# A change to a kernel

A Trainium2 kernel in raw Bass. Each change is traced through the code before it is run; then its result is given, and at the end why.

## The inputs

From the reference program:

~~~python
kernel_name = 'mk_hybrid_d1_jaxref_r8_5c95a9'
~~~

The reference program's inputs, by name, type and shape:

~~~text
L0_attn_a_x: float32 [8, 512, 128]
L0_attn_a_W_q: float32 [128, 128]
L0_attn_a_b_q: float32 [128]
L0_attn_a_W_k: float32 [128, 128]
L0_attn_a_b_k: float32 [128]
L0_attn_a_W_v: float32 [128, 128]
L0_attn_a_b_v: float32 [128]
L0_attn_a_W_o: float32 [128, 128]
L0_attn_a_b_o: float32 [128]
L0_attn_b_W_dq: float32 [64, 128]
L0_attn_b_W_uq: float32 [128, 64]
L0_attn_b_W_dkv: float32 [64, 128]
L0_attn_b_W_uk: float32 [128, 64]
L0_attn_b_W_uv: float32 [128, 64]
L0_attn_b_W_o: float32 [128, 128]
L0_ffn_scale: float32 [128]
L0_ffn_centroids: float32 [8, 128]
L0_ffn_up_w: float32 [8, 128, 512]
L0_ffn_down_w: float32 [8, 256, 128]
~~~

## The kernel

This version passes the check below. Parts that the changes do not touch are left out, as marked.

~~~python
from contextlib import ExitStack
import concourse.bass as bass
from concourse import mybir
F32, BF16, I32 = mybir.dt.float32, mybir.dt.bfloat16, mybir.dt.int32
ALU = mybir.AluOpType
ACT = mybir.ActivationFunctionType
AX = mybir.AxisListType
P = 128
LN_EPS = 1e-5
RMS_EPS = 1e-6
MASKED = -1e30
STACK = 48
# ... lines 13 to 16 left out
def hybrid_layers(nc, x_in, Wq, bq, Wk, bk, Wv, bv, Wo, bo, Wdq, Wuq, Wdkv, Wuk, Wuv, Wob, ffn_scale,
                  centroids, up_w, down_w, out):
    B, S, C = x_in.shape
    NT = S // P
    TILES = B * NT
    H = 16
    DH = C // H
    NJ = H // 2
    QUADS = H // 4
    SCALE = float(DH) ** -0.5
    L = Wdq.shape[0]
    E = centroids.shape[0]
    F = down_w.shape[1]
    FC = F // P
    SLOTS = (TILES * P + E * (P - 1)) // P
    GROUP = 3
# ... lines 33 to 35 left out
    with ExitStack() as ctx:
        def sb(name, shape, dt=F32):
            return ctx.enter_context(nc.sbuf_tensor(name, shape, dt))
        def psum(name, shape, dt=F32):
            return ctx.enter_context(nc.psum_tensor(name, shape, dt))
        def sem(name):
            return ctx.enter_context(nc.semaphore(name))
# ... lines 43 to 68 left out
        qf = sb("qf", [P, S])
        kf = sb("kf", [P, S])
        q_rest = sb("q_rest", [P, S])
        k_rest = sb("k_rest", [P, S])
        q3 = sb("q3", [P, 3, S], BF16)
        k3 = sb("k3", [P, 3, S], BF16)
        q_stack = sb("q_stack", [P, 2, NJ, S], BF16)
        k_stack = sb("k_stack", [P, 2, NJ, S], BF16)
# ... lines 77 to 94 left out
        o_T = sb("o_T", [P, 2, S])
        recip = sb("recip", [P, NT, 4])
        attn = sb("attn", [P, NT, C])
        attnT = sb("attnT", [P, S])
# ... lines 99 to 102 left out
        centT = sb("centT", [P, E])
        cent_m2T = sb("cent_m2T", [P, E])
# ... lines 105 to 110 stand in the diff
        tile_no = sb("tile_no", [P, TILES])
        token_no = sb("token_no", [P, 1])
        unused_row = sb("unused_row", [P, SLOTS])
# ... lines 114 to 117 left out
        farther = sb("farther", [P, TILES, E])
        candidate = sb("candidate", [P, TILES, E])
# ... lines 120 to 126 stand in the diff
        slots_i = sb("slots_i", [P, 2, E], I32)
        slots_of = sb("slots_of", [P, E])
# ... lines 129 to 134 left out
        token_of = sb("token_of", [P, SLOTS])
        unused = sb("unused", [P, SLOTS])
        partition_of = sb("partition_of", [P, SLOTS])
# ... lines 138 to 140 left out
        slot_hot = q_stack[:, 1].rearrange("p j s -> p (j s)")[:, 0:TILES * 3 * SLOTS].rearrange(
            "p (t n s) -> p t n s", n=3, s=SLOTS)
        slot_past = sb("slot_past", [1, SLOTS, E])
        slot_f = sb("slot_f", [1, SLOTS])
        slot_expert = sb("slot_expert", [1, SLOTS], I32)
        rows = sb("rows", [P, 2, GROUP, C])
# ... lines 147 to 155 left out
        s_ps = [psum(f"s_ps{i}", [P, S]) for i in range(3)]
# ... lines 157 to 164 left out
        bias_ready = sem("bias_ready")
        consts_ready = sem("consts_ready")
        pool_step = sem("pool_step")
        ones_ready = sem("ones_ready")
# ... lines 169 to 183 left out
        xT_ready = sem("xT_ready")
# ... lines 185 to 187 left out
        qf_ready = sem("qf_ready")
        kf_ready = sem("kf_ready")
        v_ready = sem("v_ready")
        q3_ready = sem("q3_ready")
        k3_ready = sem("k3_ready")
        q3_saved = sem("q3_saved")
# ... lines 194 to 199 stand in the diff
        maxT_full = sem("maxT_full")
        maxT_ready = sem("maxT_ready")
# ... lines 202 to 222 left out
        place_ready = sem("place_ready")
# ... lines 224 to 227 left out
        setup_step = sem("setup_step")
# ... lines 229 to 234 stand in the diff
        x_saved = sem("x_saved")
# ... lines 236 to 249 left out
        N_LOADS, N_LATE_LOADS = 6, 12
# ... lines 251 to 259 stand in the diff
        def run_slots(eng, layer, slot):
            b0 = layer * B
            for n in range(QUADS + 1):
                slot(b0 + n // QUADS, n // QUADS % 2, b0 // 2, n % QUADS)
            with eng.Fori(b0 // 2, b0 // 2 + B // 2 - 1) as i:
# ... lines 265 to 268 left out
            for n in range(QUADS * (B - 1) + 1, QUADS * (B + 1) + 1):
                slot(b0 + n // QUADS, n // QUADS % 2, b0 // 2 + n // QUADS // 2, n % QUADS)
# ... lines 271 to 278 left out
        def _(sp):
            def load(dst, src, loaded=loaded):
                sp.dma_start(dst, src).then_inc(loaded, 16)
# ... lines 282 to 304 left out
            def place_max(g, p, q):
                sp.wait_ge(max_parts_ready, 4 * g + q + 1)
                for half in range(2):
                    for part in range(MROWS):
                        row = half * 64 + STACK + part
                        dst = q_stack[row:row + 1, p, 2 * q:2 * q + 2, :]
# ... lines 311 to 317 stand in the diff
                    r = slice(64 * half, 64 * half + 64)
                    for slot, n, part, part_step in runs:
                        src = (parts[r, part:part + n, :] if part_step else
                               parts[r, part, :].unsqueeze(1).broadcast_to([64, n, S]))
                        sp.dma_start(rows[half, slot:slot + n].rearrange("s r t -> r s t"), src).then_inc(saved, 16)
# ... lines 323 to 325 left out
                save_rows(g, k3_ready, k3, k_rows, K_RUNS, k3_saved)
# ... lines 327 to 332 stand in the diff
                    for half in range(2):
                        sp.dma_start(stack[half * 64:half * 64 + STACK, p, 4 * pair:4 * pair + 4, :],
                                     rows[half].rearrange("s (d j) t -> (s d) j t", j=NJ)[:, 4 * pair:4 * pair + 4, :]
                                     ).then_inc(stacked[p][pair], 16)
            def save_x(ffn):
                for b in range(B):
                    sp.wait_ge(xs_ready, ffn * B + b + 1)
                    sp.dma_start(x_rows[b * S:(b + 1) * S, :].rearrange("(t p) c -> p t c", p=P),
                                 x_routed[:, b * NT:(b + 1) * NT, :]).then_inc(x_saved, 16)
            def load_y(ffn):
                for k in range(2):
                    sp.wait_ge(y_saved[k], 16 * GROUP * GROUPS_OF[k] * (ffn + 1))
# ... lines 345 to 348 left out
            for layer in range(2):
                if layer == 1:
                    sp.wait_ge(stacked[1][1], 64 * (B // 2))
# ... lines 352 to 355 left out
                def slot(g, p, h, q):
                    g1, p1, q1 = earlier(g, p, h, q, 1)
                    if q == 2 and within(g + 1, layer):
                        sp.wait_ge(stacked[p][1], 64 * (h + 1))
                        sp.sem_inc(sp_waited, 1)
# ... lines 361 to 364 left out
                    if q >= 2 and within(g + 1, layer):
                        if not (isinstance(g, int) and g == layer * B):
                            sp.wait_ge(st_full, 40 * g - 20 if q == 2 else 40 * g)
                            sp.sem_inc(sp_waited, 1)
# ... lines 369 to 372 left out
            with sp.Fori(0, B) as i:
                sp.wait_ge(y_added, B + i + 1)
                sp.dma_start(out[i].rearrange("(t p) c -> p t c", p=P),
                             x_sb[:, bass.ds(i * NT, NT), :]).then_inc(stored, 16)
            sp.wait_ge(stored, 16 * B)
        @block.gpsimd
        def _(pool):
            def settle():
                pool.sem_inc(pool_waited, 1)
            def step(ins, n):
                ins.then_inc(pool_step, 1)
# ... lines 384 to 389 stand in the diff
            pool.tensor_copy(ident_bf[:], ident[:]).then_inc(consts_ready, 1)
            step(pool.memset(mask2[:], 0.0), 3)
            pool.affine_select(out=mask2[:], in_=mask2[:], compare_op=ALU.is_ge, fill=MASKED, base=0,
                               pattern=[[0, 2], [-1, P]], channel_multiplier=1).then_inc(consts_ready, 1)
            step(pool.memset(mask2T[:], 0.0), 4)
            pool.affine_select(out=mask2T[:], in_=mask2T[:], compare_op=ALU.is_ge, fill=MASKED, base=0,
# ... lines 396 to 402 stand in the diff
                                                   (tile_no, [[1, TILES]], 0, 0), (token_no, [[0, 1]], 1, 1),
                                                   (unused_row, [[P, SLOTS]], TILES * P + 1, 1)):
                pool.iota(numbers[:], pattern=pattern, base=base, channel_multiplier=step_p,
                          allow_small_or_imprecise_dtypes=True).then_inc(setup_step, 1)
            pool.memset(counts[:], 0.0).then_inc(setup_step, 1)
            pool.memset(slots_f[:], 0.0).then_inc(setup_step, 1)
            pool.wait_ge(setup_step, 9)
# ... lines 410 to 415 stand in the diff
            pool.memset(credit[:, 1:2], 0.0).then_inc(q3_ready, 1)
            pool.memset(credit[:, 8:9], 0.0).then_inc(rstd_ready, 1)
            STEP0 = 4
            STEPS = 2 + 4
            def attention_root(layer, part):
                tiles = slice(0, NT) if part == 0 else slice(NT, TILES)
                n = 2 * layer + part + 1
                pool.wait_ge(att_mean_ready, n)
                pool.tensor_scalar(att_var_eps[:, tiles], att_mean_var[:, tiles, 1], LN_EPS, None,
                                   ALU.add).then_inc(att_root_step, 1)
# ... lines 426 to 428 left out
            def split_queries(g, base):
                pool.wait_ge(qf_ready, g + 1)
                settle()
                step(pool.tensor_tensor(out=q_rest[:], in0=qf[:], in1=q3[:, 0, :], op=ALU.subtract), base + 1)
                step(pool.tensor_copy(q3[:, 1, :], q_rest[:]), base + 2)
                pool.tensor_tensor(out=q3[:, 2, :], in0=q_rest[:], in1=q3[:, 1, :],
                                   op=ALU.subtract).then_inc(q3_ready, 1)
            def split_max(g, base, q):
# ... lines 437 to 439 left out
                pool.tensor_tensor(out=max_parts[:, q, 1, :], in0=neg_maxT[:, q, :],
                                   in1=max_parts[:, q, 0, :], op=ALU.subtract).then_inc(max_parts_ready, 1)
            def ffn_root(g, ffn):
                n = [6 * g]
                def next_reads(ins):
                    ins.then_inc(ffn_pool_step, 1)
                    n[0] = n[0] + 1
                    pool.wait_ge(ffn_pool_step, n[0])
                    settle()
                tiles = bass.ds((g - ffn * B) * NT, NT)
                half = minus_half[:, 0:NT]
                pool.wait_ge(mean_ready, g + 1)
                settle()
                next_reads(pool.tensor_scalar(rms[:, 0, :], batch_mean_var[:, :, 1], LN_EPS, None, ALU.add))
                next_reads(pool.tensor_tensor(out=rms[:, 1, :], in0=rms[:, 0, :], in1=half, op=ALU.pow))
                next_reads(pool.tensor_tensor(out=rms[:, 2, :], in0=batch_mean_var[:, :, 1], in1=rms[:, 1, :],
                                              op=ALU.mult))
                next_reads(pool.tensor_tensor(out=rms[:, 3, :], in0=rms[:, 2, :], in1=rms[:, 1, :], op=ALU.mult))
                next_reads(pool.tensor_scalar(rms[:, 4, :], rms[:, 3, :], RMS_EPS, None, ALU.add))
                next_reads(pool.tensor_tensor(out=rms[:, 5, :], in0=rms[:, 4, :], in1=half, op=ALU.pow))
# ... lines 460 to 465 stand in the diff
                    if w >= 2:
                        pool.wait_ge(rowsT_full, w0 + w - 1)
                    for j in range(GROUP):
                        n = GROUP * w + j
                        pool.indirect_dma_start(rows[:, w % 2, j, :], None, x_rows,
                                                bass.IndirectOffsetOnAxis(ap=read_row[:, n:n + 1], axis=0)
                                                ).then_inc(rows_loaded[w % 2], 16)
                def send(w):
                    pool.wait_ge(y_copied, w0 + w + 1)
                    for j in range(GROUP):
                        n = GROUP * w + j
                        pool.indirect_dma_start(y_rows, bass.IndirectOffsetOnAxis(ap=write_row[:, n:n + 1], axis=0),
# ... lines 478 to 486 left out
                        send(w - 1)
# ... lines 488 to 498 stand in the diff
                        else:
                            n = base + q - 1 + (2 if q >= 2 and within(g + 1, layer) else 0)
                        split_max(g1, n, q1)
                    if q == 1 and within(g + 1, layer):
                        split_queries(g + 1, base + 1)
# ... lines 504 to 509 stand in the diff
                return [(k, NT - 1, 0)]
# ... lines 511 to 520 left out
        def _(pe):
            def mm(o, l, r, start=True, stop=True, **kw):
                return pe.matmul(o, l, r, start=start, stop=stop, skip_group_check=True, **kw)
            pe.wait_ge(consts_ready, 7)
            mm(s_ps[0][:, 0:P], ident_bf[:], ident_bf[:]).then_inc(xT_full, 1)
            mm(s_ps[1][:, 0:P], ident_bf[:], ident_bf[:]).then_inc(pv_done, PT_BUFS)
            mm(s_ps[2][:, 0:P], ident_bf[:], ident_bf[:]).then_inc(oTT_full, OT_BUFS)
# ... lines 528 to 532 left out
            def fold():
# ... lines 534 to 538 left out
                mm(a_ps[:, 0:C], w_dq[:], w_uqT[:]).then_inc(fold_done, 1)
                mm(d_ps[:, 0:C], w_uqT[:], w_dq[:]).then_inc(fold_done, 1)
                pe.wait_ge(fold_copied, 4)
                mm(a_ps[:L, 0:C], w_uk[:], qeffT[:]).then_inc(fold_done, 1)
                mm(d_ps[:L, 0:C], w_uv[:], w_obT[:]).then_inc(fold_done, 1)
                pe.wait_ge(fold_copied, 6)
                mm(a_ps[:, 0:C], w_dkv[:], keffT[:]).then_inc(fold_done, 1)
                mm(d_ps[:, 0:C], w_dkv[:], veff[:]).then_inc(fold_done, 1)
# ... lines 547 to 549 left out
            def transpose_x(g):
                pe.wait_ge(xn_ready, g + 1)
                for t in range(NT):
# ... lines 553 to 565 stand in the diff
                        ins = mm(a_ps[:, tok(t)], ones_row[:], b_v[:, 0, :], start=False)
                ins.then_inc(v_full, 1)
            def scores(g, p, q, u):
                half, k = u % 2, u // 2
                n = 40 * g + 10 * q + u
                pe.wait_ge(s_free, S_BANKS + n if 10 * q + u == 0 else n + 1)
                ps = s_ps[(10 * q + u) % S_BANKS]
                if k < 2:
                    mm(ps[:, 3 * P:4 * P], ident_bf[:], mask2[:, 0, :], start=True, stop=False)
                elif k < 4:
                    mm(ps[:, 2 * P:4 * P], ident_bf[:], mask2[:], start=True, stop=False)
# ... lines 577 to 585 left out
            def scores_T(g, p, q, u):
                half, k = u % 2, u // 2
# ... lines 588 to 627 left out
            def transpose_attn(g):
                pe.wait_ge(attn_ready, 4 * g + 4)
                for t in range(NT):
                    ins = pe.transpose(a_ps[:, tok(t)], attn[:, t, :], ident[:, :])
                ins.then_inc(attnT_full, 1)
            def project_out(g):
                pe.wait_ge(attnT_ready, 1 + g + 1)
                for t in range(NT):
                    mm(d_ps[:, tok(t)], attnT[:, tok(t)], w_o[:], start=(t == 0), stop=False)
                    ins = mm(d_ps[:, tok(t)], ones_row[:], b_o[:], start=False)
# ... lines 638 to 647 stand in the diff
                pe.wait_ge(xs_ready, ffn * B + b + 1)
                for t in range(NT):
                    ins = pe.transpose(XT_PS[b % 2][:, tok(t)], x_routed[:, b * NT + t, :], ident[:, :])
                ins.then_inc(xsT_full, 1)
# ... lines 652 to 662 stand in the diff
                             slot_hot[:, t, 1:3, :].rearrange("p n s -> p (n s)"), start=(t == 0),
                             stop=(t == TILES - 1))
                ins.then_inc(tokens_full, 1)
            def experts(ffn):
                w0 = ffn * GROUPS
                hT_ps = (st_ps[0], st_ps[1], pv_ps)
                def transpose_rows(k, m):
                    pe.wait_ge(rows_loaded[k], 16 * GROUP * (m + 1 + GROUPS_OF[k] * ffn))
                    for j in range(GROUP):
                        ins = pe.transpose(a_ps[:, j * P:(j + 1) * P], rows[:, k, j, :], ident[:, :])
# ... lines 673 to 710 left out
                transpose_hidden(GROUPS - 1)
                down(GROUPS - 1)
# ... lines 713 to 720 stand in the diff
                def slot(g, p, h, q):
                    g1, p1, q1 = earlier(g, p, h, q, 1)
# ... lines 723 to 727 left out
                    for u in range(10):
# ... lines 729 to 736 left out
                        if q == 1 and within(g + 1, layer):
                            if u == 4:
                                pe.wait_ge(v_ready, 1 + g + 1)
                                if layer == 0 and within(g - 2, layer):
# ... lines 741 to 749 stand in the diff
                            transpose_max(g1, q1, g, q, layer)
                        if q == 0 and layer == 0 and within(g - 2, layer):
                            if u == 1:
                                pe.wait_ge(v_ready, 1 + (g if not isinstance(g, int) else min(g + 1, b0 + B)))
# ... lines 754 to 760 left out
                        if u == 6 and within(g4, layer):
# ... lines 762 to 766 left out
                                d_ps_left(g, q, layer)
# ... lines 768 to 774 stand in the diff
                route(B - 1, layer)
# ... lines 776 to 779 left out
                pe.wait_ge(place_ready, layer + 1)
# ... lines 781 to 786 stand in the diff
            act.copy(credit[0:1, 6:7], ones_row[0:1, 0:1]).then_inc(v_ready, 1)
            act.copy(credit[32:33, 4:5], ones_mat[32:33, 0:1]).then_inc(attnT_ready, 1)
            def copy_xT(g):
                act.wait_ge(xT_full, 1 + g + 1)
                act.copy(xnT[:], a_ps[:]).then_inc(xT_ready, 1)
            def scale_xT(b, ffn):
# ... lines 793 to 796 left out
                act.activation(xsT[b % 2][:], XT_PS[b % 2][:], ACT.Identity, scale=scale_col[:, 0:1])
                act.activation(xsT_sq[b % 2][:], XT_PS[b % 2][:], ACT.Square, scale=scale_col[:, 0:1]
                               ).then_inc(norm_sq_ready, 1)
            def expert_group(w):
                for j in range(GROUP):
                    act.wait_ge(up_full, GROUP * w + j + 1)
                    act.activation(gate[:, j, :], s_ps[j][:, F:2 * F], ACT.Silu).then_inc(gate_ready, 1)
            def number_partitions(ffn):
                act.wait_ge(slots_marked, ffn + 1)
                act.activation(slot_hot[:, :, 2, :], slot_hot[:, :, 0, :], ACT.Identity,
# ... lines 807 to 810 left out
                               scale=scale_col[:, 0:1]).then_inc(rowsT_ready, 1)
# ... lines 812 to 825 stand in the diff
            def copy_v(g, p):
                act.wait_ge(v_full, g + 1)
                ins = act.copy(v_ext[:, p, :, :, 0:DH], a_ps[:].rearrange("p (t h d) -> p t h d", t=NT, h=H))
# ... lines 829 to 835 left out
            def copy_oT(g, q):
# ... lines 837 to 839 left out
                act.copy(o_T[:, q % 2, :], pv_ps[:]).then_inc(oT_ready, 1)
# ... lines 841 to 849 stand in the diff
                    if within(g - 1, layer):
                        copy_oT(g - 1, q)
                    for u in range(10):
# ... lines 853 to 856 left out
                        if q == 1 and within(g + 1, layer):
# ... lines 858 to 872 stand in the diff
                number_partitions(layer)
# ... lines 874 to 880 left out
        def _(dve):
            def split_columns(dst, src):
                for half in range(2):
                    ins = dve.tensor_copy(
# ... lines 885 to 892 stand in the diff
                ins = split_columns((w_q, w_k)[n][:, 0, :], w_natural[:, n, :])
# ... lines 894 to 896 left out
            dve.tensor_copy(b_qk[:].rearrange("p n e -> p (n e)"), d_ps[:, 0:2 * E]).then_inc(bias_ready, 1)
# ... lines 898 to 928 left out
            def normalize(g, layer, tiles=range(NT)):
                if 0 in tiles:
                    dve.wait_ge(att_rstd_ready, 2 * layer + (1 if isinstance(g, int) and g == layer * B else 2))
# ... lines 932 to 938 left out
            def row_max(g, q, u):
                half, k = u % 2, u // 2
                dve.wait_ge(s_full, 40 * g + 10 * q + u + 1)
                ps = s_ps[(10 * q + u) % S_BANKS]
                out_ = neg_max[:, q, :].rearrange("p (h j t) -> p h j t", h=2, j=2)[:, half]
                if k == 4:
                    ins = dve.tensor_reduce(out_[:, :, 1], ps[:].rearrange("p (h w) -> p h w", h=2),
                                            axis=AX.X, op=ALU.max, negate=True)
                else:
                    for head, t, col in s_bank(k):
                        ins = dve.tensor_reduce(out_[:, head, t:t + 1], ps[:, col:col + (t + 1) * P],
                                                axis=AX.X, op=ALU.max, negate=True)
                ins.then_inc(s_free, 1)
# ... lines 952 to 957 stand in the diff
                dve.wait_ge(k_split_step, 2 * g + 1)
                dve.tensor_copy(k3[:, 1, :], k_rest[:]).then_inc(k_split_step, 1)
                dve.wait_ge(k_split_step, 2 * g + 2)
                dve.tensor_tensor(out=k3[:, 2, :], in0=k_rest[:], in1=k3[:, 1, :],
                                  op=ALU.subtract).then_inc(k3_ready, 1)
            def divide(g, q, layer, base):
# ... lines 964 to 967 left out
                dve.wait_ge(dve_step, base + 1)
                dve.tensor_tensor(out=attn[:, :, 32 * q:32 * q + 32].rearrange("p t (h d) -> p t h d", h=4),
                                  in0=o[:, :, :, 0:DH], in1=recip[:][:, :, :, None].broadcast_to([P, NT, 4, DH]),
                                  op=ALU.mult).then_inc(attn_ready, 1)
            CHOOSE_STEPS, PLACE_STEPS = 4, 23
            def ffn_normalize(b, ffn):
                done = ffn * B + b
                if b == 0:
                    dve.wait_ge(pv_done, PT_BUFS + QUADS * B * (ffn + 1) - 1)
# ... lines 977 to 989 left out
                dve.tensor_tensor(out=x_sb[:, b * NT:b * NT + NT, :], in0=xl[:], in1=x_sb[:, b * NT:b * NT + NT, :],
                                  op=ALU.add).then_inc(skip_added, 1)
            def choose(ffn, base):
                def next_reads(ins, n):
                    ins.then_inc(ffn_step, 1)
                    dve.wait_ge(ffn_step, base + n)
# ... lines 996 to 1008 left out
            def places(ffn, base):
                n = [base]
                def next_reads(ins):
                    ins.then_inc(ffn_step, 1)
                    n[0] += 1
                    dve.wait_ge(ffn_step, n[0])
# ... lines 1015 to 1029 left out
                while shift < E:
                    next_reads(dve.tensor_tensor(out=slots_f[:, 1 - j, E:], in0=slots_f[:, j, E:],
                                                 in1=slots_f[:, j, E - shift:2 * E - shift], op=ALU.add))
                    j, shift = 1 - j, 2 * shift
                next_reads(dve.tensor_tensor(out=base_row[:], in0=slots_f[:, j, E:], in1=slots_of[:],
                                             op=ALU.subtract))
                next_reads(dve.scalar_tensor_tensor(
                    out=place[:, 0], in0=base_row[:].unsqueeze(2).broadcast_to([P, E, TILES]), scalar=float(P),
                    in1=counts[:, k, :, PAD - 1:PAD - 1 + TILES], op0=ALU.mult, op1=ALU.add))
                next_reads(dve.tensor_tensor(out=place[:, 1], in0=s_ps[0][:, 0:E * TILES].rearrange(
                    "p (e t) -> p e t", e=E), in1=place[:, 0], op=ALU.add))
# ... lines 1041 to 1051 stand in the diff
                dve.tensor_copy(slot_of[:], place_i[:, 1])
                next_reads(dve.tensor_copy(row_of[:], place_i[:, 2]))
# ... lines 1054 to 1065 stand in the diff
                dve.wait_ge(tokens_step, 2 * ffn + 1)
                dve.scalar_tensor_tensor(out=token_of[:], in0=tile, scalar=float(P), in1=partition_of[:],
                                         op0=ALU.mult, op1=ALU.add)
                dve.scalar_tensor_tensor(out=unused[:], in0=partition_of[:], scalar=0.0, in1=unused_row[:],
                                         op0=ALU.is_equal, op1=ALU.mult).then_inc(tokens_step, 1)
                dve.wait_ge(tokens_step, 2 * ffn + 2)
                dve.tensor_scalar(read_row[:], token_of[:], -1.0, 0.0, ALU.add, ALU.max)
                dve.scalar_tensor_tensor(out=write_row[:], in0=token_of[:], scalar=-1.0, in1=unused[:],
                                         op0=ALU.add, op1=ALU.add).then_inc(tokens_ready, 1)
                assert n[0] - base == PLACE_STEPS, n[0] - base
            hT_ps = (st_ps[0], st_ps[1], pv_ps)
            def gate_hidden(w):
                for j in range(GROUP):
                    dve.wait_ge(gate_ready, GROUP * w + j + 1)
                    dve.tensor_tensor(out=hidden[:, j, :], in0=s_ps[j][:, 0:F], in1=gate[:, j, :],
                                      op=ALU.mult).then_inc(hidden_ready, 1)
# ... lines 1082 to 1107 left out
            def fold_copies():
# ... lines 1109 to 1128 left out
                dve.tensor_tensor(out=cent_sqT[:], in0=centT[:], in1=centT[:], op=ALU.mult).then_inc(fold_copied, 1)
            def add_y(b):
                dve.wait_ge(returned[b], 16)
                dve.tensor_tensor(out=x_sb[:, b * NT:(b + 1) * NT, :], in0=y_routed[:, b * NT:(b + 1) * NT, :],
                                  in1=x_sb[:, b * NT:(b + 1) * NT, :], op=ALU.add).then_inc(y_added, 1)
                dve.wait_ge(y_added, b + 1)
            def start_batch(layer, b):
                if layer == 0:
                    dve.wait_ge(loaded_x[min(b, 1)], 16 if b == 0 else 16 * (B - 1))
                else:
                    add_y(b)
                attention_means(layer, b)
# ... lines 1141 to 1149 stand in the diff
                    fold_copies()
                def slot(g, p, h, q):
                    g1, p1, q1 = earlier(g, p, h, q, 1)
                    if q == 0 and layer == 1 and within(g - 2, layer):
# ... lines 1154 to 1160 stand in the diff
                            row_max(g, q, u)
                        if u == 2 and within(g1, layer):
# ... lines 1163 to 1169 left out
                        if q == 0 and within(g - 2, layer):
                            if u == 4 and layer == 0:
                                dve.wait_ge(proj_full, g - 1)
                                dve.tensor_tensor(out=x_tile(g - 2, 0, 0, NT),
                                                  in0=d_ps[:].rearrange("p (t c) -> p t c", t=NT),
                                                  in1=x_tile(g - 2, 0, 0, NT), op=ALU.add).then_inc(x_updated, 1)
# ... lines 1176 to 1181 left out
                base = 1 + layer * (CHOOSE_STEPS + PLACE_STEPS)
# ... lines 1183 to 1185 left out
                if layer == 1:
                    for b in range(B):
                        dve.wait_ge(returned[b], 16 * 2)
                        dve.tensor_tensor(out=x_sb[:, b * NT:(b + 1) * NT, :], in0=y_routed[:, b * NT:(b + 1) * NT, :],
                                          in1=x_sb[:, b * NT:(b + 1) * NT, :], op=ALU.add).then_inc(y_added, 1)
# ... lines 1191 to 1210 left out
~~~

## The check

Each version is built for the chip and then run in the instruction-level simulator with its race detector on. The run must end, and the outputs must be finite and agree with the reference within bounds. A version can fail by a data race, a semaphore race, a deadlock, NaN or inf, wrong values, a read of memory that it has not written, or a refusal by the build. The simulator fills memory that was never written with NaN and refuses most reads of bytes that still belong to an earlier tile. The race detector takes semaphore waits and drains, with what follows from them, as order. Queue order serves between TensorE's matmuls and transposes, except in the row-tile case below; on another engine it does not order a compute instruction's write after an earlier compute instruction's read, whatever the distance. It also counts as data races, when nothing orders them, two engines on one PSUM bank and 32-partition quadrant, reads included; two matmuls from different row tiles of one tiling mode into one bank and quadrant; and two Pool instructions in which different Q7 cores both read or both write the same 16 partitions, the cores being counted from each operand's start partition. A wait on an engine's compute instruction covers its earlier compute instructions. Most reads of SBUF or PSUM bytes last written under another tensor's name are refused, padding included.

## Change 1, to the kernel above

~~~diff
--- before.py
+++ after.py
@@ -105,6 +105,8 @@
         cent_sqT = sb("cent_sqT", [P, E])
         ones_mat = sb("ones_mat", [P, P])
         before = sb("before", [P, P])
+        before_bf = sb("before_bf", [P, P], BF16)
+        ones_bf = sb("ones_bf", [P, P], BF16)
         expert_row = sb("expert_row", [P, TILES, E])
         slot_no = sb("slot_no", [P, SLOTS])
         row_no = sb("row_no", [P, P])
@@ -120,7 +122,7 @@
         chosen = sb("chosen", [P, TILES])
         xsT = (xnT, qf)
         xsT_sq = (kf, q_rest)
-        one_hot = sb("one_hot", [P, E, TILES])
+        one_hot = sb("one_hot", [P, E, TILES], BF16)
         PAD = TILES // 2
         counts = sb("counts", [P, 2, E, PAD + TILES])
         slots_f = sb("slots_f", [P, 2, 2 * E])
@@ -194,6 +196,7 @@
         k3_saved = sem("k3_saved")
         stacked = [[sem(f"stacked{i}_{pair}") for pair in range(2)] for i in range(2)]
         k_split_step = sem("k_split_step")
+        q_split_step = sem("q_split_step")
         ordered = sem("ordered")
         s_full = sem("s_full")
         s_free = sem("s_free")
@@ -229,6 +232,7 @@
         slots_marked = sem("slots_marked")
         rows_marked = sem("rows_marked")
         slots_numbered = sem("slots_numbered")
+        tiles_numbered = sem("tiles_numbered")
         tokens_full = sem("tokens_full")
         tokens_ready = sem("tokens_ready")
         tokens_step = sem("tokens_step")
@@ -251,9 +255,10 @@
         GROUPS_OF = ((GROUPS + 1) // 2, GROUPS // 2)
         XT_PS = (s_ps[0], s_ps[1])
         dist = s_ps[2][:, 0:TILES * E].rearrange("p (t e) -> p t e", e=E)
-        ROUTED_AT = {QUADS * B + 2: range(3), QUADS * B + 3: range(3, 6), QUADS * B + 4: range(6, 7)}
-        def routed_in(g, q, layer):
-            return ROUTED_AT.get(QUADS * (g - layer * B) + q, ()) if isinstance(g, int) else ()
+        NORMALIZED_AT = {QUADS * B + 2: range(3), QUADS * B + 3: range(3, 6), QUADS * B + 4: range(6, 7)}
+        TRANSPOSED_AT = {QUADS * B + 2: range(3), QUADS * B + 3: range(3, 4), QUADS * B + 4: range(4, 7)}
+        def routed_in(at, g, q, layer):
+            return at.get(QUADS * (g - layer * B) + q, ()) if isinstance(g, int) else ()
         block = ctx.enter_context(nc.Block())
         def tok(t):
             return slice(t * P, (t + 1) * P)
@@ -311,7 +316,6 @@
                         sp.dma_start(dst.rearrange("o j (t q) -> o (j t) q", q=P),
                                      max_parts[8 * half:8 * half + 8, q, part, :]
                                      ).then_inc(max_placed[q % 2], 16)
-            sp.wait_ge(ones_ready, 2)
             def save_rows(g, ready, parts, rows, runs, saved):
                 sp.wait_ge(ready, 1 + g + 1)
                 for half in range(2):
@@ -327,6 +331,8 @@
             def save_queries(g):
                 save_rows(g, q3_ready, q3, q_rows, Q_RUNS, q3_saved)
             def load_stacks(g, p, pair):
+                if isinstance(g, int) and g < 2:
+                    sp.wait_ge(ones_ready, 2 * g + 2)
                 sp.wait_ge(k3_saved, 96 * g + 96)
                 sp.wait_ge(q3_saved, 96 * g + 96)
                 for rows, stack in ((k_rows, k_stack), (q_rows, q_stack)):
@@ -384,6 +390,7 @@
                 pool.wait_ge(pool_step, n)
                 if not isinstance(n, int):
                     settle()
+            pool.memset(ones_mat[:], 1.0).then_inc(setup_step, 2)
             step(pool.memset(ident[:], 0.0), 1)
             step(pool.affine_select(out=ident[:], in_=ident[:], compare_op=ALU.not_equal, fill=1.0, base=0,
                                     pattern=[[-1, P]], channel_multiplier=1), 2)
@@ -396,7 +403,6 @@
                                pattern=[[0, 2], [1, P]], channel_multiplier=-1).then_inc(consts_ready, 1)
             pool.memset(ones_row[:], 1.0).then_inc(consts_ready, 1)
             pool.memset(minus_half[:], -0.5).then_inc(consts_ready, 1)
-            pool.memset(ones_mat[:], 1.0).then_inc(setup_step, 1)
             pool.iota(expert_row[:], pattern=[[0, TILES], [1, E]], base=0, channel_multiplier=0,
                       allow_small_or_imprecise_dtypes=True).then_inc(setup_step, 1)
             for numbers, pattern, base, step_p in ((slot_no, [[1, SLOTS]], 0, 0), (row_no, [[1, P]], 0, 0),
@@ -410,6 +416,9 @@
             pool.affine_select(out=before[:], in_=ones_mat[:], compare_op=ALU.is_gt, fill=0.0, base=0,
                                pattern=[[1, P]], channel_multiplier=-1).then_inc(setup_step, 1)
             pool.wait_ge(setup_step, 10)
+            pool.tensor_copy(before_bf[:], before[:]).then_inc(setup_step, 1)
+            pool.tensor_copy(ones_bf[:], ones_mat[:]).then_inc(setup_step, 1)
+            pool.wait_ge(setup_step, 12)
             pool.memset(v_ext[:], 0.0).then_inc(consts_ready, 1)
             pool.wait_ge(consts_ready, 6)
             pool.memset(v_ext[:, :, :, :, DH:DH + 1], 1.0).then_inc(consts_ready, 1)
@@ -460,6 +469,11 @@
                 pool.tensor_tensor(out=rstd[:, tiles], in0=rms[:, 1, :], in1=ones_mat[:, 0:NT], op=ALU.mult)
                 pool.tensor_tensor(out=both_rstd[:, tiles], in0=rms[:, 5, :], in1=rms[:, 1, :],
                                    op=ALU.mult).then_inc(rstd_ready, 1)
+            def number_tiles(ffn):
+                pool.wait_ge(slots_marked, ffn + 1)
+                pool.tensor_tensor(out=slot_hot[:, :, 1, :], in0=slot_hot[:, :, 0, :],
+                                   in1=tile_no[:].unsqueeze(2).broadcast_to([P, TILES, SLOTS]),
+                                   op=ALU.mult).then_inc(tiles_numbered, 1)
             def move_rows(ffn):
                 w0 = ffn * GROUPS
                 def fetch(w):
@@ -488,11 +502,10 @@
                 send(GROUPS - 1)
             for layer in range(2):
                 attention_root(layer, 0)
-                split_queries(layer * B, STEP0 + STEPS * layer * B)
                 attention_root(layer, 1)
                 def slot(g, p, h, q):
                     g1, p1, q1 = earlier(g, p, h, q, 1)
-                    base = STEP0 + 2 + STEPS * g
+                    base = STEP0 - 2 * layer + STEPS * g
                     if within(g1, layer):
                         if q == 0:
                             n = base - 1 if within(g, layer) else base - 1 - 2
@@ -504,6 +517,7 @@
                     if q == 0 and within(g - 2, layer):
                         ffn_root(g - 2, layer)
                 run_slots(pool, layer, slot)
+                number_tiles(layer)
                 move_rows(layer)
         def s_bank(k):
             if k < 2:
@@ -553,13 +567,13 @@
                     ins = pe.transpose(a_ps[:, tok(t)], xn[:, t, :], ident[:, :])
                 ins.then_inc(xT_full, 1)
             def project_q(g, layer):
-                pe.wait_ge(xT_ready, g + 1)
+                pe.wait_ge(kf_ready, g + 1)
                 mm(a_ps[:], w_q[:, layer, :], xnT[:]).then_inc(q_full, 1)
             def project_k(g, layer):
-                pe.wait_ge(qf_ready, g + 1)
+                pe.wait_ge(xT_ready, g + 1)
                 mm(a_ps[:], w_k[:, layer, :], xnT[:]).then_inc(k_full, 1)
             def project_v(g, layer):
-                pe.wait_ge(kf_ready, g + 1)
+                pe.wait_ge(qf_ready, g + 1)
                 for t in range(NT):
                     ins = mm(a_ps[:, tok(t)], xnT[:, tok(t)], w_v[:, layer, :], start=(t == 0), stop=(layer == 1))
                     if layer == 0:
@@ -638,10 +652,11 @@
                 ins.then_inc(proj_full, 1)
             def distances(b, ffn):
                 pe.wait_ge(norm_sq_ready, ffn * B + b + 1)
+                if b == 0:
+                    mm(dist, ones_mat[:], cent_sqT[:].unsqueeze(1).broadcast_to([P, TILES, E]), start=True, stop=False)
                 for t in range(NT):
                     o = dist[:, b * NT + t, :]
-                    mm(o, xsT[b % 2][:, tok(t)], cent_m2T[:], start=(b == 0 and t == 0), stop=False)
-                    mm(o, ones_mat[:], cent_sqT[:], start=False, stop=False)
+                    mm(o, xsT[b % 2][:, tok(t)], cent_m2T[:], start=False, stop=False)
                     ins = mm(o, xsT_sq[b % 2][:, tok(t)], ones_mat[:, 0:E], start=False)
                 ins.then_inc(dist_full, 1)
             def route(b, ffn):
@@ -652,11 +667,12 @@
                 if b > 0:
                     distances(b - 1, ffn)
             def count_tokens():
-                mm(s_ps[0][:, 0:E * TILES], before[:], one_hot[:].rearrange("p e t -> p (e t)"))
-                mm(s_ps[1][:, 0:E * TILES], ones_mat[:], one_hot[:].rearrange("p e t -> p (e t)")
+                mm(s_ps[0][:, 0:E * TILES], before_bf[:], one_hot[:].rearrange("p e t -> p (e t)"))
+                mm(s_ps[1][:, 0:E * TILES], ones_bf[:], one_hot[:].rearrange("p e t -> p (e t)")
                    ).then_inc(counts_full, 1)
             def find_tokens(ffn):
                 pe.wait_ge(slots_numbered, ffn + 1)
+                pe.wait_ge(tiles_numbered, ffn + 1)
                 pe.wait_ge(rows_marked, ffn + 1)
                 for t in range(TILES):
                     ins = mm(s_ps[0][:, 0:2 * SLOTS], row_hot[:, t, :],
@@ -713,8 +729,8 @@
             for layer in range(2):
                 b0 = layer * B
                 transpose_x(b0)
+                project_k(b0, layer)
                 project_q(b0, layer)
-                project_k(b0, layer)
                 project_v(b0, layer)
                 if layer == 0:
                     fold()
@@ -741,9 +757,9 @@
                                     pe.wait_ge(attnT_ready, g)
                                 transpose_x(g + 1)
                             if u == 6:
+                                project_k(g + 1, layer)
+                            if u == 8:
                                 project_q(g + 1, layer)
-                            if u == 8:
-                                project_k(g + 1, layer)
                         if q == 3 and u == 1 and within(g + 1, layer):
                             project_v(g + 1, layer)
                         if u == 1 and within(g1, layer):
@@ -768,7 +784,7 @@
                             transpose_o(g4, q)
                         if u in VALUES_AT and within(g3, layer):
                             weigh_values(g3, p3, q3_, VALUES_AT.index(u))
-                    for b in routed_in(g, q, layer):
+                    for b in routed_in(TRANSPOSED_AT, g, q, layer):
                         route(b, layer)
                 run_slots(pe, layer, slot)
                 pe.wait_ge(x_updated, 1 + B * (layer + 1))
@@ -781,6 +797,13 @@
                 experts(layer)
         @block.scalar
         def _(act):
+            def fill_ones(p):
+                act.wait_ge(setup_step, 2)
+                for half in range(2):
+                    rows = slice(half * 64 + 32, half * 64 + 64)
+                    act.copy(k_stack[rows, p, :, :].rearrange("r j s -> r (j s)"),
+                             ones_mat[rows, 0:1].broadcast_to([32, NJ * S])).then_inc(ones_ready, 1)
+            fill_ones(0)
             act.wait_ge(consts_ready, 7)
             act.copy(credit[0:1, 4:5], ones_row[0:1, 0:1]).then_inc(exp_done, ST_BANKS)
             act.copy(credit[0:1, 5:6], ones_row[0:1, 0:1]).then_inc(oT_ready, 1)
@@ -812,14 +835,14 @@
             def copy_q(g, layer):
                 act.wait_ge(q_full, g + 1)
                 act.wait_ge(q3_ready, g + 1)
-                if layer == 0:
-                    act.wait_ge(bias_ready, 1)
                 bias = {"bias": b_qk[:, 0, 0:1]} if layer == 0 else {}
                 act.activation(q3[:, 0, :], a_ps[:], ACT.Identity, **bias)
                 act.activation(qf[:], a_ps[:], ACT.Identity, **bias).then_inc(qf_ready, 1)
             def copy_k(g, layer):
                 act.wait_ge(k_full, g + 1)
                 act.wait_ge(k3_ready, g + 1)
+                if layer == 0:
+                    act.wait_ge(bias_ready, 1)
                 bias = {"bias": b_qk[:, 1, 0:1]} if layer == 0 else {}
                 act.activation(k3[:, 0, :], a_ps[:], ACT.Identity, **bias)
                 act.activation(kf[:], a_ps[:], ACT.Identity, **bias).then_inc(kf_ready, 1)
@@ -841,9 +864,11 @@
             for layer in range(2):
                 b0 = layer * B
                 copy_xT(b0)
+                copy_k(b0, layer)
                 copy_q(b0, layer)
-                copy_k(b0, layer)
                 copy_v(b0, 0)
+                if layer == 0:
+                    fill_ones(1)
                 def slot(g, p, h, q):
                     g2, p2, q2 = earlier(g, p, h, q, 2)
                     g3, p3, q3_ = earlier(g, p, h, q, 3)
@@ -858,15 +883,15 @@
                             if u == 5:
                                 copy_xT(g + 1)
                             if u == 7:
+                                copy_k(g + 1, layer)
+                            if u == 9:
                                 copy_q(g + 1, layer)
-                            if u == 9:
-                                copy_k(g + 1, layer)
                         if q == 3 and u == 2 and within(g + 1, layer):
                             copy_v(g + 1, 1 - p)
                         if q == 0 and u == 2 and layer == 0 and within(g - 2, layer):
                             act.wait_ge(attnT_full, g - 1)
                             act.copy(attnT[:], a_ps[:]).then_inc(attnT_ready, 1)
-                    for b in routed_in(g, q, layer):
+                    for b in routed_in(TRANSPOSED_AT, g, q, layer):
                         scale_xT(b, layer)
                 run_slots(act, layer, slot)
                 scale_xT(B - 1, layer)
@@ -885,8 +910,6 @@
                         dst[:, half * 64:half * 64 + 64].rearrange("p (d q h) -> p d q h", q=QUADS, h=2),
                         src.rearrange("p (q r h d) -> p r d q h", q=QUADS, r=2, h=2)[:, half])
                 return ins
-            for half in range(2):
-                dve.memset(k_stack[half * 64 + 32:half * 64 + 64, :, :, :], 1.0).then_inc(ones_ready, 1)
             dve.wait_ge(loaded, 16 * N_LOADS)
             for n in range(2):
                 split_columns(b_ordered[:, n, :], b_natural[:, n, :])
@@ -952,6 +975,14 @@
             def copy_maxT(g, q):
                 dve.wait_ge(maxT_full, 4 * g + q + 1)
                 dve.tensor_copy(neg_maxT[:, q, :], d_ps[0:16, 0:P]).then_inc(maxT_ready, 1)
+            def split_first_queries(layer):
+                dve.wait_ge(qf_ready, layer * B + 1)
+                dve.tensor_tensor(out=q_rest[:], in0=qf[:], in1=q3[:, 0, :], op=ALU.subtract).then_inc(q_split_step, 1)
+                dve.wait_ge(q_split_step, 2 * layer + 1)
+                dve.tensor_copy(q3[:, 1, :], q_rest[:]).then_inc(q_split_step, 1)
+                dve.wait_ge(q_split_step, 2 * layer + 2)
+                dve.tensor_tensor(out=q3[:, 2, :], in0=q_rest[:], in1=q3[:, 1, :],
+                                  op=ALU.subtract).then_inc(q3_ready, 1)
             def split_keys(g):
                 dve.wait_ge(kf_ready, g + 1)
                 dve.tensor_tensor(out=k_rest[:], in0=kf[:], in1=k3[:, 0, :], op=ALU.subtract).then_inc(k_split_step, 1)
@@ -1041,11 +1072,6 @@
                 next_reads(dve.tensor_tensor(out=place[:, 2], in0=place[:, 1], in1=one_hot[:], op=ALU.mult))
                 next_reads(dve.tensor_reduce(place_f[:], place[:, 2].rearrange("p e t -> p t e"), axis=AX.X,
                                              op=ALU.add))
-                next_reads(dve.tensor_tensor(out=slot_past[:], in0=slot_no[0:1, :].unsqueeze(2).broadcast_to([1, SLOTS, E]),
-                                             in1=slots_f[0:1, j, E:].unsqueeze(1).broadcast_to([1, SLOTS, E]),
-                                             op=ALU.is_ge))
-                next_reads(dve.tensor_reduce(slot_f[:], slot_past[:], axis=AX.X, op=ALU.add))
-                dve.tensor_scalar(slot_expert[:], slot_f[:], float(E - 1), None, ALU.min).then_inc(place_ready, 1)
                 next_reads(dve.tensor_copy(place_i[:, 0], place_f[:]))
                 dve.tensor_scalar(place_i[:, 1], place_i[:, 0], P.bit_length() - 1, None, ALU.arith_shift_right)
                 next_reads(dve.tensor_scalar(place_i[:, 2], place_i[:, 0], P - 1, None, ALU.bitwise_and))
@@ -1054,12 +1080,14 @@
                 dve.tensor_tensor(out=slot_hot[:, :, 0, :], in0=slot_no[:].unsqueeze(1).broadcast_to([P, TILES, SLOTS]),
                                   in1=slot_of[:].unsqueeze(2).broadcast_to([P, TILES, SLOTS]),
                                   op=ALU.is_equal).then_inc(slots_marked, 1)
-                dve.wait_ge(slots_marked, ffn + 1)
-                dve.tensor_tensor(out=slot_hot[:, :, 1, :], in0=slot_hot[:, :, 0, :],
-                                  in1=tile_no[:].unsqueeze(2).broadcast_to([P, TILES, SLOTS]), op=ALU.mult)
                 dve.tensor_tensor(out=row_hot, in0=row_no[:].unsqueeze(1).broadcast_to([P, TILES, P]),
                                   in1=row_of[:].unsqueeze(2).broadcast_to([P, TILES, P]),
                                   op=ALU.is_equal).then_inc(rows_marked, 1)
+                next_reads(dve.tensor_tensor(out=slot_past[:], in0=slot_no[0:1, :].unsqueeze(2).broadcast_to([1, SLOTS, E]),
+                                             in1=slots_f[0:1, j, E:].unsqueeze(1).broadcast_to([1, SLOTS, E]),
+                                             op=ALU.is_ge))
+                next_reads(dve.tensor_reduce(slot_f[:], slot_past[:], axis=AX.X, op=ALU.add))
+                dve.tensor_scalar(slot_expert[:], slot_f[:], float(E - 1), None, ALU.min).then_inc(place_ready, 1)
                 dve.wait_ge(tokens_full, ffn + 1)
                 tile, partition = s_ps[0][:, 0:SLOTS], s_ps[0][:, SLOTS:2 * SLOTS]
                 dve.tensor_copy(partition_of[:], partition).then_inc(tokens_step, 1)
@@ -1141,9 +1169,11 @@
             for layer in range(2):
                 start_batch(layer, 0)
                 normalize(layer * B, layer)
-                for b in range(1, 4):
-                    start_batch(layer, b)
+                start_batch(layer, 1)
+                start_batch(layer, 2)
                 split_keys(layer * B)
+                start_batch(layer, 3)
+                split_first_queries(layer)
                 for b in range(4, B):
                     start_batch(layer, b)
                 if layer == 0:
@@ -1154,7 +1184,7 @@
                         dve.wait_ge(attn_ready, 4 * g - 4)
                         dve.tensor_tensor(out=x_tile(g - 2, 1, 0, NT), in0=attn[:], in1=x_tile(g - 2, 1, 0, NT),
                                           op=ALU.add).then_inc(x_updated, 1)
-                    for b in routed_in(g, q, layer):
+                    for b in routed_in(NORMALIZED_AT, g, q, layer):
                         ffn_normalize(b, layer)
                     for u in range(10):
                         if within(g, layer):
~~~

### Trace

1. The hunks, in order.
- `before_bf`, `ones_bf`: two [128,128] BF16 tensors, 256 B per partition each; `one_hot` becomes BF16.
- Semaphores `q_split_step` and `tiles_numbered` are new.
- `ROUTED_AT` becomes `NORMALIZED_AT` (DVE) and `TRANSPOSED_AT` (PE, ACT).
- SP: the wait on `ones_ready` 2 moves into `load_stacks`, as `2 * g + 2` for integer g < 2.
- Pool setup: `ones_mat` memset moves first, adding 2 to `setup_step`; two copies and a wait for 12 come after the wait for 10.
- Pool: `number_tiles` is added, the layer's first `split_queries` goes, and `base` changes.
- PE and ACT: K is projected and copied before Q; the `bias_ready` wait moves to `copy_k`.
- PE: `distances` seeds the centroid term once; `count_tokens` uses BF16; `find_tokens` waits on `tiles_numbered`.
- ACT: `fill_ones(0)` and `fill_ones(1)` replace the DVE memsets.
- DVE: `split_first_queries` is added; `slot_past`, `slot_f` and `slot_expert` move later; the tile multiply goes.

2. K before Q. `project_k(g)` waits `xT_ready` g+1, `copy_k` waits `k_full` and `k3_ready` g+1, `project_q` waits `kf_ready` g+1, `copy_q` waits `q_full`, and `project_v` waits `qf_ready` g+1. Each write of `a_ps` follows the previous copy out of it. The chain is K, Q, V on both engines: in the loop PE issues at u=6 and 8, ACT at 7 and 9. `copy_k` runs first, so its `bias_ready` wait also comes before `copy_q` reads `b_qk` on the same engine. No cycle appears.

3. The Pool step base. After the identity and masks `pool_step` is 4. Layer 0, g=0, `base = 4`: at q=1 `split_max` uses n=4 and reaches 5, then `split_queries(1, 5)` waits 6 and 7; q=2 has n = 4+1+2 = 7 and reaches 8; q=3 reaches 9; at g=1, q=0, base is 10 and n=9, reaching 10. The last max of layer 0 has base 4+6B and n = 6B+1, reaching 6B+2. Layer 1 starts at 4-2+6B = 6B+2. The counts agree.

4. First queries. Does `q3_ready` have two racing writers? Pool's credit makes it 1, DVE's `split_first_queries(0)` makes it 2, and `copy_q(1)` waits `q3_ready` 2 before producing `qf_ready` 2, which Pool's split for g=1 waits on. The increments are ordered. Within the DVE helper, `q_split_step` goes 1, 2 in layer 0 and 3, 4 in layer 1; the waits `2 * layer + 1` and `+ 2` match.

5. Ones in `k_stack`. `fill_ones(p)` writes rows 32-63 and 96-127, while `load_stacks` writes rows 0-47 and 64-111, so they overlap in 32-47 and 96-111 and the load must come second. Each fill adds 2 in all: g=0 waits 2, g=1 waits 4. `run_slots` gives integer g for its first five slots, so a load for batch 1 issued from batch 0 takes the test. Partition starts 32 and 96 with 32 rows are legal. `fill_ones` reads `ones_mat` after `setup_step` 2, which only its memset's +2 can provide first. This closes at `sp.wait_ge(ones_ready, 2 * g + 2)`.

6. The `setup_step` count. Before the change the increments were `ones_mat` 1, `expert_row` 1, five iotas (`slot_no`, `row_no`, `tile_no`, `token_no`, `unused_row`), `counts` 1, `slots_f` 1: total 9, the value of `pool.wait_ge(setup_step, 9)`. The `affine_select` into `before` then made 10, the value of the next wait.
After the change: `ones_mat` 2, `expert_row` 3, iotas 4 to 8, `counts` 9, `slots_f` 10. The first wait is still 9, and is met by `counts`, one instruction short. The `affine_select` reads `ones_mat`, which 9 does cover, so that read is safe. It raises the count to 11.

7. The next wait is `pool.wait_ge(setup_step, 10)`. Does it cover `before`? Value 10 is supplied by the `slots_f` memset, issued ahead of the `affine_select`. A wait on a compute instruction covers that engine's earlier compute instructions, not a later one. So `pool.tensor_copy(before_bf[:], before[:])` is issued with nothing that waits on the completion of the write of `before`.
Could another line supply the order? Between the `affine_select` and the copy stands only that wait. No `settle`, drain or other semaphore stands there, and `settle` itself only increments `pool_waited`.
Could Pool's queue order serve? The check takes semaphore waits and drains as order and grants queue order to TensorE only. The Trainium skill's GPSIMD page also says completion gates what waits on the instruction's semaphore and does not hold back the next Pool instruction. Its specific stale-read hazard concerns different cores; here both operands start at partition 0 and each core reads its own rows. So a stale value is not shown, but the unordered read-after-write is one the detector reports.

8. The wait for 12 is likewise met by the first copy (11 to 12), leaving `ones_bf` at 13 uncovered. Other engines reach it through the later `consts_ready` increments on Pool: PE waits `consts_ready` 7, and that covers the earlier Pool copies. This does not repair step 7, whose reader is ahead of it.
Is it a semaphore race instead? All the increments come from Pool, in one order, so 10 always belongs to `slots_f`; the fault is what the wait fails to cover.

9. Routing. `number_tiles` reads `slot_hot[:, :, 0]` after `slots_marked` and writes plane 1; PE waits `tiles_numbered`. ACT writes plane 2. `place_ready` still follows `slot_expert`, and `next_reads` is still counted 23 times. `dist` is started over the whole range at b=0, so the later `start=False` products add. The BF16 matmuls have both operands BF16, and 0 and 1 are exact. The lines around PE's `place_ready` wait are partly left out; nothing printed makes a cycle.

10. Weighing. Values, slots and the reordered projections hold. One fault is certain from the counts and lies in the setup code, executed once at the start: `ones_mat` now adds 2 while the waits 9 and 10 keep their old values, so the copy of `before` is not ordered after its write. The forecast is a data race on `before` between Pool's `affine_select` and `tensor_copy`.

Verdict before the run: it fails with a data race (chance of passing: 10 in 100).

### Result

The version failed with a data race.

~~~text
RaceCondition: Single-core race (core 0)
READ(before) without proper synchronization with prior op WRITE(before) which is Pool instruction #24, but this READ is only synchronized with Pool instructions through #23.
Prior Instruction I-712 :  PL TensorScalarAffineSelect wait:S[setup_step]>=9 out=[dt.float32@before_set:[[128, 128], [1, 128]]] in=[R[Pool_zero], dt.float32@ones_mat_set:[[128, 128], [1, 128]]] base=0 pattern=[[1, 128]] channel_multiplier=-1 compare_op=AluOpType.is_gt fill_value=nan  update:S[setup_step]++1
Current Instruction I-714 :  PL TensorCopy wait:S[setup_step]>=10 out=[dt.bfloat16@before_bf_set:[[128, 128], [1, 128]]] in=[dt.float32@before_set:[[128, 128], [1, 128]]]  update:S[setup_step]++1
~~~

## Trying a fix

Steps 6 and 7 found it: instruction #24 is the `affine_select` into `before` (I-712), the reader is I-714, and its wait for 10 ends at #23, the `slots_f` memset. Step 8's uncovered `ones_bf` is the same slip; `ones_mat` must add 1.

~~~diff
--- before.py
+++ after.py
@@ -391,5 +391,5 @@
                 if not isinstance(n, int):
                     settle()
-            pool.memset(ones_mat[:], 1.0).then_inc(setup_step, 2)
+            pool.memset(ones_mat[:], 1.0).then_inc(setup_step, 1)
             step(pool.memset(ident[:], 0.0), 1)
             step(pool.affine_select(out=ident[:], in_=ident[:], compare_op=ALU.not_equal, fill=1.0, base=0,
@@ -799,5 +799,5 @@
         def _(act):
             def fill_ones(p):
-                act.wait_ge(setup_step, 2)
+                act.wait_ge(setup_step, 1)
                 for half in range(2):
                     rows = slice(half * 64 + 32, half * 64 + 64)
~~~

The count becomes 9 at `slots_f`, 10 at the `affine_select`, then 11 and 12 at the two copies, so the waits for 9, 10 and 12 each cover their last producer. `fill_ones` waits for 1, which the `ones_mat` memset supplies first. No space is added. The risk is a second fault behind this early one, in the split of the first queries, the stack fills or the moved routing lines, parts of which are left out. Chance of passing: 85 in 100.

The patched version passed the check.

The pass confirms that `ones_mat` adding 1 cures the fault by real ordering; the patched version was not run on a chip. Nothing of the change is given up. "`ones_mat` must add 1" is too strong: keeping 2 and raising the waits 9, 10 and 12 by one would also restore the order. The lowered wait in `fill_ones` was not tested alone; a wait for 2, then met by `expert_row`, would still cover `ones_mat`.

## Why change 1 failed

The rule comes from the check's text: a wait orders the compute instruction that supplies the waited value and that engine's earlier compute instructions, never a later one.

Before the change the increments summed to 9 ahead of the `affine_select` and 10 after it, so each wait covered everything issued before it.

Chip harm is unclear. Both operands start at partition 0, so each Q7 core reads only rows it wrote, while the stale reads that the Trainium skill's GPSIMD page reports are between different cores.

The trace in hindsight. The forecast was right. Steps 6 and 7 decided it, and both hold. The short wait for 12 in step 8 is a true miscount too, as is the short first wait for 9; the patched version closes both by lowering the running total by one. The result settles that the detector reports a Pool read-after-write even with both operands starting at partition 0. Step 3's n+1 for `split_max` rests partly on left-out lines, as does step 9's remark on 23 `next_reads`. The patched version keeps those reorderings and passes the check.

To carry over. When a change alters one increment on a counting semaphore, or adds instructions to its chain, re-add the running total and name the instruction that supplies each waited value, checking that it is the last producer the next read needs, or, where that producer is a compute instruction, a compute instruction that the same engine issues after it.
